# A change to a kernel

A Trainium2 kernel in raw Bass. Each change is traced through the code before it is run; then its result is given, and at the end why.

## The inputs

The reference program's inputs, by name, type and shape:

~~~text
L0_attn_x: float32 [8, 1024, 128]
L0_attn_time_maa_k: float32 [1, 1, 128]
L0_attn_time_maa_v: float32 [1, 1, 128]
L0_attn_time_maa_r: float32 [1, 1, 128]
L0_attn_time_maa_g: float32 [1, 1, 128]
L0_attn_time_decay: float32 [16, 1]
L0_attn_time_faaaa: float32 [16, 1]
L0_attn_Wr: float32 [128, 128]
L0_attn_Wk: float32 [128, 128]
L0_attn_Wv: float32 [128, 128]
L0_attn_Wg: float32 [128, 128]
L0_attn_Wo: float32 [128, 128]
L0_attn_ln_w: float32 [128]
L0_attn_ln_b: float32 [128]
L0_ffn_Wfc_s: float32 [128, 512]
L0_ffn_bfc_s: float32 [512]
L0_ffn_Wproj_s: float32 [512, 128]
L0_ffn_bproj_s: float32 [128]
L0_ffn_Wr: float32 [128, 8]
L0_ffn_Wfc: float32 [8, 128, 512]
L0_ffn_bfc: float32 [8, 512]
L0_ffn_Wproj: float32 [8, 512, 128]
L0_ffn_bproj: float32 [8, 128]
~~~

## The kernel

This version passes the check below. Parts that the changes do not touch are left out, as marked.

~~~python
import concourse.bass as bass
from concourse import mybir
from contextlib import ExitStack
F32 = mybir.dt.float32
F16 = mybir.dt.float16
U32 = mybir.dt.uint32
ALU = mybir.AluOpType
ACT = mybir.ActivationFunctionType
AX = mybir.AxisListType
B, T, C = 8, 1024, 128
H, N = 16, 8
P = 128
TOK = 512
Q = TOK // P
TILES = B * T // TOK
PAIRS = TILES // 2
E = 8
EXP = E + 1
HID = 512
J = HID // P
EPS_LN = 1e-5
EPS_GN = 1e-5 * 64
W_SCALE = 2.0 ** 8
X_SCALE = 2.0 ** 8
H_SCALE = 2.0 ** 6
G_SCALE = 2.0 ** 8
FC_DESCALE = 1.0 / (W_SCALE * X_SCALE)
PROJ_DESCALE = 1.0 / (H_SCALE * W_SCALE)
BIAS_DESCALE = 1.0 / (G_SCALE * W_SCALE)
PG = 32
NEWTON = 3
GUESS = 0x5F3759DF
R_, K_, V_, G_, O_ = range(5)
MAA_K, MAA_V, MAA_R, MAA_G, LN_W, LN_B, BFC = range(7)
NB_MAA = MAA_G + 1
NB = BFC + EXP * J
RS = 4
SPLIT_AHEAD = 12
CH = 512
def is_int(t):
    return isinstance(t, int)
def build(nc, x, maa_k, maa_v, maa_r, maa_g, decay, faaaa, wr, wk, wv, wg, wo, ln_w, ln_b,
          wfc_s, bfc_s, wproj_s, bproj_s, w_router, wfc, bfc, wproj, bproj, out):
    ctx = ExitStack()
    with ctx:
        def sb(name, shape, dt=F32):
            return ctx.enter_context(nc.sbuf_tensor(name, shape, dt))
        def sem(name):
            return ctx.enter_context(nc.semaphore(name))
# ... lines 50 to 70 left out
        WORK = 16400
        work = sb("work", [P, WORK])
        cut_at = [0]
        def cut(n, dt=F32):
            words = n if dt == F32 else n // 2
            a = cut_at[0]
            cut_at[0] += words
            assert cut_at[0] <= WORK, cut_at
            v = work[:, a:a + words]
            return v if dt == F32 else v.bitcast(dt)
        xn = cut(TOK)
        xT = [cut(TOK + 1) for _ in range(2)]
# ... lines 83 to 86 left out
        kch = [cut(TOK) for _ in range(2)]
        rch = [cut(TOK) for _ in range(2)]
        kv = [cut(TOK) for _ in range(2)]
        S_AT = cut_at[0]
# ... lines 91 to 94 left out
        S = [cut(TOK + 2) for _ in range(N)]
        rS = [cut(TOK) for _ in range(RS)]
        uk = cut(TOK)
        ruk = cut(TOK)
        woraw, prow_rest = (cut(C) for _ in range(2))
        prow_rest = prow_rest[0:NB - NB_MAA, :]
# ... lines 101 to 109 left out
        A_END = cut_at[0]
# ... lines 111 to 163 left out
        bank = [ctx.enter_context(nc.psum_tensor(f"bank{i}", [P, 512], F32)) for i in range(8)]
        s = {n: sem(n) for n in (
            "params_in other_params_in wexp_in x_first_in x_other_in x_second_in x_rest_in out_done "
            "const pool_set setup_t setup_ev late_t late_ev bias_zero bias_hi g3_zero late_lo decay_ps decay_e decay_r wvrep_done xt0_zero split_s split_hi split_lo "
            "a_sum a_sq a_ve a_rstd a_nm a_nmr a_xn a_xT_ps a_xT a_edge a_xx a_mix a_k_ps a_r_ps a_g_ps a_k a_uk a_r a_g "
            "a_vrep a_kv a_carry a_scan a_rs a_sel a_yev a_vt a_ruk a_rk_ps a_rk a_yu a_yT a_y "
            "g_s g_yc g_sq g_v g_ve g_hv g_shift g_guess g_newton g_yn b_ynT b_zT b_zz b_o b_ost b_omv b_ove b_ors b_dd b_x1 "
            "b_xst b_xmv b_xve b_xrs b_xn2 b_xn2T b_xh b_xl b_lg b_mx b_lgd b_ex b_se b_rse b_pr b_top b_tix "
# ... lines 172 to 176 left out
        def tile_of(res, t):
            return res[:, bass.ts(t, TOK)]
        def chunk_of(res, t, q):
            return res[:, bass.ds(t * TOK + q * P, P)]
        def fc(e):
            return 2 * e
        def proj(e):
            return 2 * e + 1
        def w_hi(i):
            return wexp[:, i * CH:i * CH + CH // 2].bitcast(F16)
        def w_lo(i):
            return wexp[:, i * CH + CH // 2:(i + 1) * CH].bitcast(F16)
        def w_stage(i):
            return wexp[:, (i + 1) * CH:(i + 2) * CH]
        def chunks_at(e):
            return range(SPLIT_AHEAD + e, min(SPLIT_AHEAD + e + 1, 2 * EXP))
        def wait_past(eng, name, value):
            if not isinstance(value, int) or value > 0:
                eng.wait_ge(s[name], value)
        def wait_apart(eng, name, value):
            if not isinstance(value, int):
                eng.to_reg(value)
            eng.wait_ge(s["const"], 1)
            eng.wait_ge(s[name], value)
        block = ctx.enter_context(nc.Block())
        @block.sync
        def _(sp):
# ... lines 204 to 211 left out
            sp.dma_start(dcol[:, 1:2], faaaa).then_inc(s["params_in"], 16)
            sp.dma_start(xd[:, 0, Q:2 * Q, :], xv[:, 0, Q:2 * Q, :]).then_inc(s["x_other_in"], 16)
            sp.dma_start(woraw, wo).then_inc(s["other_params_in"], 16)
            for r, m in ((LN_W, ln_w), (LN_B, ln_b)):
# ... lines 216 to 227 left out
            for b in range(1, B):
                sp.dma_start(xd[:, b, :, :], xv[:, b, :, :]).then_inc(s["x_second_in" if b == 1 else "x_rest_in"], 16)
            for e in range(EXP):
                sp.dma_start(w_stage(fc(e)), wfc[e] if e < E else wfc_s).then_inc(s["wexp_in"], 16)
                src = wproj[e] if e < E else wproj_s
                sp.dma_start(w_stage(proj(e)).rearrange("p (j c) -> p j c", c=C),
                             src.rearrange("(j p) c -> p j c", p=P)).then_inc(s["wexp_in"], 16)
# ... lines 235 to 241 left out
        N_PARAMS = 16 * (4 + 4 + 2)
        N_OTHER_PARAMS = 16 * (1 + 2 + 2 + 1 + 3 * 2)
        @block.gpsimd
        def _(pool):
# ... lines 246 to 249 left out
            pool.iota(iota8[:, :], pattern=[[1, E]], base=0, channel_multiplier=0,
                      allow_small_or_imprecise_dtypes=True).then_inc(s["const"], 1)
            for i in range(2):
                pool.memset(gates[i][:, :, E:EXP], PROJ_DESCALE).then_inc(s["const"], 1)
# ... lines 254 to 266 left out
            def rsqrt(var, ve, rs, eps, s_in, n_in, s_ve, s_rs, t):
                wait_apart(pool, s_in, n_in)
                pool.tensor_scalar(ve, var, 1.0, eps, ALU.mult, ALU.add).then_inc(s[s_ve], 1)
                pool.wait_ge(s[s_ve], t + 1)
                pool.tensor_tensor(rs, ve, neghalf[:, :], ALU.pow).then_inc(s[s_rs], 1)
            def variance(mv):
                return mv.rearrange("p (q two) -> p q two", two=2)[:, :, 1]
            def a_nm(t):
                wait_past(pool, "a_xn", Q * t)
                wait_apart(pool, "a_sum", Q * t + Q)
                pool.tensor_scalar(anm, asum, -1.0 / C, 0.0, ALU.mult, ALU.add).then_inc(s["a_nm"], 1)
            def a_rstd(t):
                wait_apart(pool, "a_sq", Q * t + Q)
                pool.tensor_scalar(ave, asq, 1.0 / C, EPS_LN, ALU.mult, ALU.add).then_inc(s["a_ve"], 1)
                pool.wait_ge(s["a_ve"], t + 1)
                pool.tensor_tensor(ars, ave, neghalf[:, :], ALU.pow).then_inc(s["a_rstd"], 1)
                pool.wait_ge(s["a_rstd"], t + 1)
                pool.tensor_tensor(anmr, anm, ars, ALU.mult).then_inc(s["a_nmr"], 1)
            def a_shift(t, par, pair):
                pool.wait_ge(s["a_xT"], t + 1)
                if par:
                    pool.wait_ge(s["a_edge"], pair + 1)
                pool.tensor_tensor(xx, xT[par][:, 0:TOK], xT[par][:, 1:TOK + 1], ALU.subtract).then_inc(s["a_xx"], 1)
            def a_rs(t, par, m):
                n = N * t + m
                pool.wait_ge(s["a_sel"], n + 1)
                if m == 0:
                    pool.wait_ge(s["a_r"], t + 1)
                pool.wait_ge(s["a_scan"], n + 1)
                pool.tensor_tensor(rS[m % RS], S[m][:, 0:TOK], rch[par], ALU.mult).then_inc(s["a_rs"], 1)
            def a_ruk(t, par):
                wait_past(pool, "a_rk_ps", t)
                pool.wait_ge(s["a_r"], t + 1)
                pool.wait_ge(s["a_uk"], t + 1)
                pool.tensor_tensor(ruk, uk, rch[par], ALU.mult).then_inc(s["a_ruk"], 1)
            def a_tile(pair, par):
                t = 2 * pair + par
                last, ending = (is_int(t) and v for v in (t == TILES - 1, t >= TILES - 2))
                for m in range(N):
                    if m == 7 and not ending:
                        a_shift(t + 2, par, pair + 1)
                    if m == 7 and not last:
                        a_ruk(t + 1, 1 - par)
                    if last and m in (2, 4, 5, 6):
                        g_piece(0, 2 if m == 2 else m - 1, 0)
                    a_rs(t, par, m)
                    if m == 1 and not ending:
                        a_nm(t + 2)
                    if m == 4 and not ending:
                        a_rstd(t + 2)
            def g_piece(u, e, up):
                if e == 2:
                    wait_apart(pool, "g_v", u + 1)
                    pool.tensor_scalar(gve, v64, 1.0 / N, EPS_GN, ALU.mult, ALU.add).then_inc(s["g_ve"], 1)
                    wait_apart(pool, "g_ve", u + 1)
                    pool.tensor_scalar(ghv, gve, -0.5, 0.0, ALU.mult, ALU.add).then_inc(s["g_hv"], 1)
                if 3 <= e < 3 + NEWTON:
                    n = 4 * NEWTON * u + 4 * (e - 3)
                    if e == 3:
                        pool.wait_ge(s["g_guess"], u + 1)
                        pool.wait_ge(s["g_hv"], u + 1)
                    else:
                        pool.wait_ge(s["g_newton"], n)
                    pool.tensor_tensor(gsq, grs, grs, ALU.mult).then_inc(s["g_newton"], 1)
                    pool.wait_ge(s["g_newton"], n + 1)
                    pool.tensor_tensor(gtm, gsq, ghv, ALU.mult).then_inc(s["g_newton"], 1)
                    wait_apart(pool, "g_newton", n + 2)
                    pool.tensor_scalar(gtf, gtm, 1.0, 1.5, ALU.mult, ALU.add).then_inc(s["g_newton"], 1)
                    pool.wait_ge(s["g_newton"], n + 3)
                    pool.tensor_tensor(grs, grs, gtf, ALU.mult).then_inc(s["g_newton"], 1)
                if e == 3 + NEWTON and not (is_int(u) and u == 0):
                    wait_past(pool, "b_ynT", u - 1)
                    pool.wait_ge(s["g_newton"], 4 * NEWTON * (u + 1))
                    pool.tensor_tensor(yn[up].rearrange("p (h m) -> p h m", m=N),
                                       yc.rearrange("p (h m) -> p h m", m=N),
                                       grs.unsqueeze(2).to_broadcast([P, Q * H, N]), ALU.mult).then_inc(s["g_yn"], 1)
            def b_gate(u):
                pool.wait_ge(s["b_zT"], u + 1)
                pool.tensor_tensor(zz, zT, tile_of(gres, u), ALU.mult).then_inc(s["b_zz"], 1)
            def b_ors(u):
                rsqrt(variance(omv), ove, ors, EPS_LN, "b_omv", Q * u + Q, "b_ove", "b_ors", u)
            def b_x1(u):
                pool.wait_ge(s["b_dd"], Q * u + Q)
                pool.tensor_tensor(tile_of(xres, u), tile_of(xres, u), dd, ALU.add).then_inc(s["b_x1"], 1)
            def b_xrs(u):
                rsqrt(variance(xmv), xve, xrs, EPS_LN, "b_xmv", Q * u + Q, "b_xve", "b_xrs", u)
            def f_rs(t):
                rsqrt(variance(fmv), fve, frs, EPS_LN, "f_mv", Q * t + Q, "f_ve", "f_rs", t)
            def f_out(t):
                pool.wait_ge(s["f_dd"], Q * t + Q)
                wait_past(pool, "out_done", 16 * t)
                pool.tensor_tensor(ob, tile_of(xres, t), dd2, ALU.add).then_inc(s["f_ob"], 1)
            def b_hi(t, g, j, par):
                n = J * g + j
                if j == 0:
                    pool.wait_ge(s["b_proj"], g + 1)
                wait_apart(pool, "b_gelu", n + 1)
                pool.tensor_scalar(hh[par][j], h32[j], H_SCALE, 0.0, ALU.mult, ALU.add).then_inc(s["b_hi"], 1)
            def b_piece(u, e):
                first = is_int(u) and u == 0
                if e == 2 and not first:
                    b_gate(u)
                if e == 3:
                    b_ors(u)
                if e == 4 and not first:
                    b_x1(u)
                if e == 5:
                    b_xrs(u)
            def f_piece(t, e):
                if e == 1:
                    f_rs(t)
                if e == 2:
                    f_out(t)
            def b_tile(t, tp):
                for e in range(EXP):
                    for j in range(J):
                        b_hi(t, EXP * t + e, j, (EXP * tp + e) % 2)
                    if is_int(t) and t == 0 and e == 0:
                        for n in range(3, 3 + NEWTON + 1):
                            g_piece(1, n, 1)
                    if not is_int(t) or t + 1 < TILES:
                        b_piece(t + 1, e)
                    if not is_int(t) or t > 0:
                        f_piece(t - 1, e)
                    if not is_int(t) or t + 2 < TILES:
                        g_piece(t + 2, e, tp)
            pool.wait_ge(s["const"], 7)
            a_nm(0)
            a_rstd(0)
            pool.wait_ge(s["xt0_zero"], 1)
            a_shift(0, 0, 0)
            a_nm(1)
            a_rstd(1)
            a_ruk(0, 0)
            pool.wait_ge(s["a_mix"], 4)
            a_shift(1, 1, 0)
            a_tile(0, 0)
            a_tile(0, 1)
            with pool.Fori(1, PAIRS - 1) as i:
                a_tile(i, 0)
                a_tile(i, 1)
            a_tile(PAIRS - 1, 0)
            a_tile(PAIRS - 1, 1)
            for e in range(EXP):
                b_piece(0, e)
            g_piece(1, 2, 1)
            b_tile(0, 0)
            b_tile(1, 1)
            with pool.Fori(1, PAIRS - 1) as i:
                b_tile(2 * i, 0)
                b_tile(2 * i + 1, 1)
            b_tile(TILES - 2, 0)
            b_tile(TILES - 1, 1)
            for e in range(EXP):
                f_piece(TILES - 1, e)
        @block.scalar
        def _(act):
            def copy(o, i):
                return act.activation(o, i, ACT.Copy)
            def a_xT(t, par):
                act.wait_ge(s["a_xT_ps"], t + 1)
                copy(xT[par][:, 1:TOK + 1], bkA[:, :]).then_inc(s["a_xT"], 1)
                if par:
                    wait_past(act, "a_xT", t)
                    copy(xT[1][:, 0:1], xT[0][:, TOK:TOK + 1]).then_inc(s["a_edge"], 1)
            def a_sum(t):
                if not is_int(t) or t > 0:
                    wait_apart(act, "a_nm", t)
                for q in range(Q):
                    act.activation(xn[:, q * P:(q + 1) * P], chunk_of(xres, t, q), ACT.Copy, accum_out=asum[:, q:q + 1])\
                       .then_inc(s["a_sum"], 1)
            def a_sq(t):
                wait_past(act, "a_ve", t)
                wait_apart(act, "a_nm", t + 1)
                for q in range(Q):
                    act.activation(xn[:, q * P:(q + 1) * P], chunk_of(xres, t, q), ACT.Square, bias=anm[:, q:q + 1],
                                   accum_out=asq[:, q:q + 1]).then_inc(s["a_sq"], 1)
            def a_xn(t):
                if not is_int(t):
                    act.to_reg(t)
                    act.to_reg(t + 1)
                act.wait_ge(s["const"], 1)
                wait_past(act, "a_xT_ps", t)
                act.wait_ge(s["a_nmr"], t + 1)
                for q in range(Q):
                    act.activation(xn[:, q * P:(q + 1) * P], chunk_of(xres, t, q), ACT.Identity,
                                   bias=anmr[:, q:q + 1], scale=ars[:, q:q + 1]).then_inc(s["a_xn"], 1)
            def split(i):
                if i == 0:
                    act.wait_ge(s["wexp_in"], 16 * 2 * EXP)
                else:
                    act.wait_ge(s["split_lo"], i)
                act.activation(w_hi(i), w_stage(i), ACT.Copy, scale=W_SCALE).then_inc(s["split_hi"], 1)
            def a_k(t, par):
                act.wait_ge(s["a_k_ps"], t + 1)
                copy(kch[par], bkC[:, :]).then_inc(s["a_k"], 1)
                wait_past(act, "a_ruk", t)
                act.activation(uk, bkC[:, :], ACT.Copy, scale=ucol[:, 0:1]).then_inc(s["a_uk"], 1)
            def a_r(t, par):
                act.wait_ge(s["a_r_ps"], t + 1)
                copy(rch[par], bkB[:, :]).then_inc(s["a_r"], 1)
            def a_g(t):
                act.wait_ge(s["a_g_ps"], t + 1)
                act.activation(tile_of(gres, t), bkD[:, :], ACT.Gelu).then_inc(s["a_g"], 1)
            def a_rk(t):
                act.wait_ge(s["a_rk_ps"], t + 1)
                wait_past(act, "a_yu", t)
                copy(rk, bkB[:, 0:Q * H]).then_inc(s["a_rk"], 1)
            def a_yev(t, b):
                act.wait_ge(s["a_sel"], N * t + N // 2 * (b + 1) + RS)
                copy(ych[b], bkY[b][:, :]).then_inc(s["a_yev"], 1)
            def a_tile(t, par, first, last, ending):
                if last:
                    g_piece(0, 1)
                a_rk(t)
                if not first:
                    a_yev(t - 1, 1)
                if not ending:
                    if is_int(t):
                        if t == 0:
                            act.wait_ge(s["x_second_in"], 16)
                        else:
                            act.wait_ge(s["x_rest_in"], 16 * (B - 2))
                    a_sum(t + 2)
                    a_sq(t + 2)
                if t == TILES - 2 if is_int(t) else False:
                    split(0)
                if last:
                    split(1)
                    split(2)
                a_yev(t, 0)
                if last:
                    split(3)
                if not last:
                    a_k(t + 1, 1 - par)
                if not ending:
                    a_xn(t + 2)
                if not last:
                    a_r(t + 1, 1 - par)
                if not ending:
                    a_xT(t + 2, par)
                if not last:
                    a_g(t + 1)
            def g_piece(u, e):
                if e == 1:
                    act.wait_ge(s["g_yc"], u + 1)
                    act.activation(sq, yc, ACT.Square).then_inc(s["g_sq"], 1)
            def b_piece(u, e, up):
                if e == 1:
                    act.wait_ge(s["b_ynT"], u + 1)
                    act.activation(zT, bkX[:, :], ACT.Identity, bias=pcol[:, LN_B:LN_B + 1],
                                   scale=pcol[:, LN_W:LN_W + 1]).then_inc(s["b_zT"], 1)
                if e == 6:
                    act.wait_ge(s["b_xn2T"], u + 1)
                    act.activation(xh[up], bkX[:, :], ACT.Copy, scale=X_SCALE).then_inc(s["b_xh"], 1)
                if e == 8:
                    act.wait_ge(s["b_lgd"], u + 1)
                    act.activation(ex, lg, ACT.Exp, scale=FC_DESCALE).then_inc(s["b_ex"], 1)
            def b_g3T(u):
                act.wait_ge(s["b_gT"], u + 1)
                copy(g3T, bkX[0:3 * PG, :]).then_inc(s["b_g3T"], 1)
            def b_bias(u, up):
                wait_past(act, "f_dd", Q * (u - 1))
                act.wait_ge(s["b_bias"], u + 1)
                act.activation(acc[up], bkZ[:, :], ACT.Copy, scale=BIAS_DESCALE).then_inc(s["b_acc"], 1)
            def b_gelu(g, e, j):
                n = J * g + j
                act.wait_ge(s["b_fc"], n + 1)
                act.wait_ge(s["b_lo"], n + 1)
                act.activation(h32[j], bkF[j][:, :], ACT.Gelu_apprx_tanh, bias=pcol[:, BFC + e * J + j:BFC + e * J + j + 1],
                               scale=FC_DESCALE).then_inc(s["b_gelu"], 1)
            def b_tile(t, tp):
                for e in range(EXP):
                    for j in range(J):
                        b_gelu(EXP * t + e, e, j)
                    if e == 0:
                        b_g3T(t)
                        b_bias(t, tp)
                    if is_int(t) and t == 0:
                        for i in chunks_at(e):
                            split(i)
                    if not is_int(t) or t + 1 < TILES:
                        b_piece(t + 1, e, 1 - tp)
                    if not is_int(t) or t + 2 < TILES:
                        g_piece(t + 2, e)
            act.wait_ge(s["x_first_in"], 16)
            a_sum(0)
            a_sq(0)
            a_xn(0)
            a_xT(0, 0)
            act.wait_ge(s["decay_ps"], 1)
            act.activation(dexp[:, 0:1], bkV[0][:, 0:1], ACT.Exp).then_inc(s["decay_e"], 1)
            copy(ucol[:, :], bkV[0][:, 1:2]).then_inc(s["decay_r"], 1)
            act.wait_ge(s["decay_e"], 1)
            act.activation(wcol[:, :], dexp[:, 0:1], ACT.Exp, scale=-1.0).then_inc(s["decay_r"], 1)
            act.wait_ge(s["setup_t"], 1)
            copy(pcol[:, 0:NB_MAA], bkV[1][:, 0:NB_MAA]).then_inc(s["setup_ev"], 1)
            for n in range(4):
                act.wait_ge(s["setup_t"], n + 2)
                copy(wt[:, n, :], bank[n][:, 0:C]).then_inc(s["setup_ev"], 1)
            act.wait_ge(s["x_other_in"], 16)
            a_sum(1)
            a_sq(1)
            a_xn(1)
            a_k(0, 0)
            a_r(0, 0)
            a_g(0)
            act.wait_ge(s["other_params_in"], N_OTHER_PARAMS)
            act.activation(bps[:, :], bprow[:, :], ACT.Copy, scale=W_SCALE).then_inc(s["late_ev"], 1)
            act.activation(wrt_hi[:, :], wrt[:, :], ACT.Copy, scale=W_SCALE).then_inc(s["late_ev"], 1)
            act.wait_ge(s["late_t"], 1)
            copy(wt[:, O_, :], bank[0][:, 0:C]).then_inc(s["late_ev"], 1)
            act.wait_ge(s["late_t"], 2)
            copy(pcol[:, NB_MAA:NB], bank[1][:, 0:NB - NB_MAA]).then_inc(s["late_ev"], 1)
            a_xT(1, 1)
            a_tile(0, 0, True, False, False)
            a_tile(1, 1, False, False, False)
            with act.Fori(1, PAIRS - 1) as i:
                a_tile(2 * i, 0, False, False, False)
                a_tile(2 * i + 1, 1, False, False, False)
            a_tile(TILES - 2, 0, False, False, True)
            a_tile(TILES - 1, 1, False, True, True)
            split(4)
            b_piece(0, 1, 0)
            split(5)
            split(6)
            a_yev(TILES - 1, 1)
            for i in range(7, 10):
                split(i)
            b_piece(0, 6, 0)
            g_piece(1, 1)
            split(10)
            b_piece(0, 8, 0)
            split(11)
            b_tile(0, 0)
            b_tile(1, 1)
            with act.Fori(1, PAIRS - 1) as i:
                b_tile(2 * i, 0)
                b_tile(2 * i + 1, 1)
            b_tile(TILES - 2, 0)
            b_tile(TILES - 1, 1)
        @block.vector
        def _(dve):
            def sub_scale(o, i, mean, rstd):
                return dve.tensor_scalar(o, i, mean, rstd, ALU.subtract, ALU.mult)
            dve.memset(xT[0][:, 0:1], 0.0).then_inc(s["xt0_zero"], 1)
            dve.memset(kv[0][:, 0:1], 0.0).then_inc(s["a_sel"], RS)
            dve.memset(kv[0][:, 1:2], 0.0).then_inc(s["b_lo"], J)
            dve.memset(kv[0][:, 2:3], 0.0).then_inc(s["b_proj"], 2)
            dve.memset(kv[0][:, 3:4], 0.0).then_inc(s["b_comb"], 2 * Q)
            def a_mix(t, par, n, col):
                if n == 0:
                    dve.wait_ge(s["a_xx"], t + 1)
                if n:
                    wait_past(dve, ("a_k_ps", "a_r_ps", "a_g_ps")[n - 1], t)
                dve.scalar_tensor_tensor(out=(xmix_v[par], xmix_k, xmix_r, xmix_g)[n], in0=xx, scalar=pcol[:, col:col + 1],
                                         in1=xT[par][:, 1:TOK + 1], op0=ALU.mult, op1=ALU.add).then_inc(s["a_mix"], 1)
            MIX = (MAA_V, MAA_K, MAA_R, MAA_G)
            MIX_AT = (1, 2, 3, 5)
            def a_kv(t, par, m):
                n = N * t + m
                dve.wait_ge(s["a_vrep"], n + 1)
                if m == 0:
                    dve.wait_ge(s["a_k"], t + 1)
                dve.tensor_tensor(kv[m % 2], bkV[m % 2][:, :], kch[par], ALU.mult).then_inc(s["a_kv"], 1)
                if par:
                    dve.wait_ge(s["a_rs"], n - N + 1)
                    dve.tensor_copy(S[m][:, 0:1], S[m][:, TOK:TOK + 1]).then_inc(s["a_carry"], 1)
                else:
                    wait_past(dve, "a_rs", n - N + 1)
                    dve.memset(S[m][:, 0:1], 0.0).then_inc(s["a_carry"], 1)
            def a_scan(t, m):
                n = N * t + m
                dve.wait_ge(s["a_kv"], n + 1)
                dve.wait_ge(s["a_carry"], n + 1)
                dve.tensor_tensor_scan(S[m][:, 1:TOK + 1], wcol[:, 0:1].to_broadcast([P, TOK]), kv[m % 2],
                                       S[m][:, 0:1], ALU.mult, ALU.add).then_inc(s["a_scan"], 1)
            def split(i):
                dve.wait_ge(s["split_hi"], i + 1)
                dve.scalar_tensor_tensor(out=w_lo(i), in0=w_stage(i), scalar=W_SCALE, in1=w_hi(i),
                                         op0=ALU.mult, op1=ALU.subtract).then_inc(s["split_lo"], 1)
            def a_yu(t):
                dve.wait_ge(s["a_vt"], t + 1)
                dve.wait_ge(s["a_rk"], t + 1)
                dve.tensor_tensor(tile_of(yres, t).rearrange("p (h m) -> p h m", m=N),
                                  bkA[:, :].rearrange("p (h m) -> p h m", m=N),
                                  rk.unsqueeze(2).to_broadcast([P, Q * H, N]), ALU.mult).then_inc(s["a_yu"], 1)
            def a_y(t):
                dve.wait_ge(s["a_yu"], t + 1)
                for b in range(2):
                    dve.wait_ge(s["a_yT"], 2 * t + b + 1)
                    y = tile_of(yres, t).rearrange("p (q h b g) -> p q h b g", h=H, b=2, g=4)[:, :, :, b, :]
                    ps = (bkC, bkD)[b][:, :].rearrange("p (q g h) -> p q h g", g=4, h=32)[:, :, 0:H, :]
                    dve.tensor_tensor(y, ps, y, ALU.add).then_inc(s["a_y"], 1)
            def a_tile(t, par):
                first, last, ending = (is_int(t) and v for v in (t == 0, t == TILES - 1, t >= TILES - 2))
                for m in range(N):
                    a_kv(t, par, m)
                    if m in MIX_AT and not last:
                        n = MIX_AT.index(m)
                        a_mix(t + 1, 1 - par, n, MIX[n])
                    if m == 4 and not first:
                        a_y(t - 1)
                    if m == 4 and ending and not last:
                        split(0)
                    if last:
                        if m in (0, 2, 3):
                            g_piece(0, (m + 1) // 2)
                        if m in (3, 5, 6):
                            split(m - 2 if m == 3 else m - 3)
                        if m == 7:
                            g_yn0()
                    if m == (5 if last else 6):
                        a_yu(t)
                    a_scan(t, m)
            def stats(src, st, mv, s_st, s_mv, t):
                for q in range(Q):
                    dve.bn_stats(st[:, 6 * q:6 * q + 6], src(q)).then_inc(s[s_st], 1)
                wait_apart(dve, s_st, Q * t + Q)
                for q in range(Q):
                    dve.bn_aggr(mv[:, 2 * q:2 * q + 2], st[:, 6 * q:6 * q + 6]).then_inc(s[s_mv], 1)
            def normalise(dst, src, mv, rs, s_out):
                for q in range(Q):
                    sub_scale(dst[:, q * P:(q + 1) * P], src(q), mv[:, 2 * q:2 * q + 1],
                              rs[:, q:q + 1]).then_inc(s[s_out], 1)
            def per_expert(a):
                return a.rearrange("p (q e) -> p q e", e=E)
            def gates_part(g):
                return g3.rearrange("p (q g e) -> p q g e", g=3, e=PG)[:, :, g, 0:EXP]
            def over_experts(a):
                return a.unsqueeze(2).to_broadcast([P, Q, E])
            def g_piece(u, e):
                y3 = tile_of(yres, u).rearrange("p (h m) -> p h m", m=N)
                if e == 0:
                    dve.tensor_reduce(s64, y3, AX.X, ALU.add).then_inc(s["g_s"], 1)
                    wait_past(dve, "g_yn", u)
                    dve.wait_ge(s["g_s"], u + 1)
                    dve.scalar_tensor_tensor(out=yc.rearrange("p (h m) -> p h m", m=N),
                                             in0=s64.unsqueeze(2).to_broadcast([P, Q * H, N]), scalar=-1.0 / N,
                                             in1=y3, op0=ALU.mult, op1=ALU.add).then_inc(s["g_yc"], 1)
                if e == 1:
                    dve.wait_ge(s["g_sq"], u + 1)
                    dve.tensor_reduce(v64, sq.rearrange("p (h m) -> p h m", m=N), AX.X, ALU.add).then_inc(s["g_v"], 1)
                if e == 2:
                    dve.wait_ge(s["g_ve"], u + 1)
                    dve.tensor_scalar(gshift, gve.bitcast(U32), 1, None, ALU.logical_shift_right)\
                       .then_inc(s["g_shift"], 1)
                    dve.wait_ge(s["g_shift"], u + 1)
                    dve.tensor_scalar(grs.bitcast(U32), gshift, -1.0, float(GUESS), ALU.mult, ALU.add)\
                       .then_inc(s["g_guess"], 1)
            def g_yn0():
                dve.wait_ge(s["g_newton"], 4 * NEWTON)
                dve.tensor_tensor(yn[0].rearrange("p (h m) -> p h m", m=N), yc.rearrange("p (h m) -> p h m", m=N),
                                  grs.unsqueeze(2).to_broadcast([P, Q * H, N]), ALU.mult).then_inc(s["g_yn"], 1)
            def b_zz0():
                dve.wait_ge(s["b_zT"], 1)
                dve.tensor_tensor(zz, zT, tile_of(gres, 0), ALU.mult).then_inc(s["b_zz"], 1)
            def b_x10():
                dve.wait_ge(s["b_dd"], Q)
                dve.tensor_tensor(tile_of(xres, 0), tile_of(xres, 0), dd, ALU.add).then_inc(s["b_x1"], 1)
# ... lines 727 to 801 left out
            def b_lo(g, j, par):
                n = J * g + j
                dve.wait_ge(s["b_hi"], n + 1)
                dve.scalar_tensor_tensor(out=hl[par][j], in0=h32[j], scalar=H_SCALE, in1=hh[par][j],
                                         op0=ALU.mult, op1=ALU.subtract).then_inc(s["b_lo"], 1)
            def b_comb(t, g, e, tp, par):
                dve.wait_ge(s["b_proj"], g + 1 + 2)
                if e == 0:
                    dve.wait_ge(s["b_acc"], t + 1)
                for q in range(Q):
                    a = acc[tp][:, q * P:(q + 1) * P]
                    dve.wait_ge(s["b_comb"], Q * g + q + 1 - Q + 2 * Q)
                    dve.scalar_tensor_tensor(out=a, in0=bkP[par][:, q * P:(q + 1) * P],
                                             scalar=gates[tp][:, q, e:e + 1], in1=a,
                                             op0=ALU.mult, op1=ALU.add).then_inc(s["b_comb"], 1)
            def f_stats(t, tp):
                dve.wait_ge(s["b_comb"], Q * EXP * (t + 1) + 2 * Q)
                stats(lambda q: acc[tp][:, q * P:(q + 1) * P], fst, fmv, "f_st", "f_mv", t)
            def f_norm(t, tp):
                dve.wait_ge(s["f_rs"], t + 1)
                wait_past(dve, "f_ob", t)
                normalise(dd2, lambda q: acc[tp][:, q * P:(q + 1) * P], fmv, frs, "f_dd")
            def b_tile(t, tp):
                for e in range(EXP):
# ... lines 826 to 829 left out
                    if e:
                        b_comb(t, g - 1, e - 1, tp, 1 - par)
                    if is_int(t) and t == 0:
                        for i in chunks_at(e):
                            split(i)
# ... lines 835 to 845 left out
            for n in range(2):
                a_mix(0, 0, n, MIX[n])
            dve.wait_ge(s["setup_ev"], 5)
            for m in range(N):
                src = wt[:, V_, :].rearrange("p (h m) -> p h m", m=N)[:, :, m:m + 1].to_broadcast([P, H, N])
                dve.tensor_copy(wvrep[:, m, :].rearrange("p (h n) -> p h n", n=N), src).then_inc(s["wvrep_done"], 1)
            for n in range(2, 4):
                a_mix(0, 0, n, MIX[n])
            dve.wait_ge(s["decay_r"], 2)
            a_tile(0, 0)
            dve.wait_ge(s["late_ev"], 2)
            dve.scalar_tensor_tensor(out=wrt_lo[:, :], in0=wrt[:, :], scalar=W_SCALE, in1=wrt_hi[:, :],
                                     op0=ALU.mult, op1=ALU.subtract).then_inc(s["late_lo"], 1)
            low = slice(2 * PG, 3 * PG)
            dve.scalar_tensor_tensor(out=bps[low, :], in0=bprow[low, :], scalar=W_SCALE, in1=bps[low, :],
                                     op0=ALU.mult, op1=ALU.subtract).then_inc(s["late_lo"], 1)
            a_tile(1, 1)
            with dve.Fori(1, PAIRS - 1) as i:
                a_tile(2 * i, 0)
                a_tile(2 * i + 1, 1)
            a_tile(TILES - 2, 0)
            a_tile(TILES - 1, 1)
            split(4)
            dve.memset(g3, 0.0).then_inc(s["g3_zero"], 1)
# ... lines 870 to 900 left out
        def _(pe):
            def mm(o, lhsT, rhs, start=True, stop=True, **k):
                return pe.matmul(o, lhsT, rhs, start=start, stop=stop, **k)
            pe.wait_ge(s["const"], 7)
# ... lines 905 to 911 left out
            for n in range(4):
                pe.transpose(bank[n][:, 0:C], wraw[n], ident[:, :]).then_inc(s["setup_t"], 1)
            def a_T(t):
                pe.wait_ge(s["a_xn"], Q * t + Q)
                wait_past(pe, "a_yu", t - 1)
                for q in range(Q):
                    i = pe.transpose(bkA[:, q * P:(q + 1) * P], xn[:, q * P:(q + 1) * P], ident[:, :])
                i.then_inc(s["a_xT_ps"], 1)
            def a_k(t):
                pe.wait_ge(s["a_mix"], 4 * t + 2)
                wait_past(pe, "a_y", 2 * t - 2)
                mm(bkC[:, :], wt[:, K_, :], xmix_k).then_inc(s["a_k_ps"], 1)
            def a_r(t):
                pe.wait_ge(s["a_mix"], 4 * t + 3)
                wait_past(pe, "a_rk", t)
                mm(bkB[:, :], wt[:, R_, :], xmix_r).then_inc(s["a_r_ps"], 1)
            def a_g(t):
                pe.wait_ge(s["a_mix"], 4 * t + 4)
                mm(bkD[:, :], wt[:, G_, :], xmix_g).then_inc(s["a_g_ps"], 1)
            def a_vrep(t, par, m, lead):
                if not lead:
                    pe.wait_ge(s["a_kv"], N * t + m - 1)
                mm(bkV[m % 2][:, :], wvrep[:, m, :], xmix_v[par]).then_inc(s["a_vrep"], 1)
            def a_sel(t, m):
                if m % 4 == 0:
                    wait_past(pe, "a_yev", 2 * t - 1 + m // 4)
                pe.wait_ge(s["a_rs"], N * t + m + 1)
                g = 32 * (m % 4)
                mm(bkY[m // 4][g:g + 32, :], sel[:, :], rS[m % RS]).then_inc(s["a_sel"], 1)
            def a_vtok(t, par, last):
                pe.wait_ge(s["a_xT"], t + 1 if last else t + 2)
                for q in range(Q):
                    i = mm(bkA[:, q * P:(q + 1) * P], xmix_v[par][:, q * P:(q + 1) * P], wt[:, V_, :])
                i.then_inc(s["a_vt"], 1)
            def a_rk(t):
                pe.wait_ge(s["a_ruk"], t + 1)
                for q in range(Q):
                    i = mm(bkB[:, q * H:(q + 1) * H], ruk[:, q * P:(q + 1) * P], sel[:, 0:H])
                i.then_inc(s["a_rk_ps"], 1)
            def a_yT(t):
                for b in range(2):
                    pe.wait_ge(s["a_yev"], 2 * t + b + 1)
                    if not is_int(t) or t + 1 < TILES:
                        pe.wait_ge(s["a_g" if b else "a_uk"], t + 2)
                    for q in range(Q):
                        i = pe.transpose((bkC, bkD)[b][:, q * P:(q + 1) * P], ych[b][:, q * P:(q + 1) * P],
                                         ident[:, :])
                    i.then_inc(s["a_yT"], 1)
            def a_tile(t, par, first, last, ending):
                for m in range(N):
                    if m + 2 < N:
                        a_vrep(t, par, m + 2, False)
                    elif not last:
                        a_vrep(t + 1, 1 - par, m + 2 - N, False)
                    if m >= 2:
                        a_sel(t, m - 2)
                    elif not first:
                        a_sel(t - 1, m + N - 2)
                    if m == 1:
                        a_rk(t)
                    if m == 2 and not first:
                        a_yT(t - 1)
                    if m == 3:
                        a_vtok(t, par, last)
                    if m == 5 and not last:
                        a_k(t + 1)
                    if m == 6 and not last:
                        a_r(t + 1)
                    if m == 7 and not ending:
                        a_T(t + 2)
                    if m == 7 and not last:
                        a_g(t + 1)
            def b_piece(u, e, up):
                if e == 1:
                    wait_past(pe, "b_g3T", u)
                    pe.wait_ge(s["g_yn"], u + 1)
                    for q in range(Q):
                        i = pe.transpose(bkX[:, q * P:(q + 1) * P], yn[up][:, q * P:(q + 1) * P], ident[:, :])
                    i.then_inc(s["b_ynT"], 1)
                if e == 2:
                    wait_past(pe, "b_acc", u)
                    pe.wait_ge(s["b_zz"], u + 1)
                    for q in range(Q):
                        i = mm(bkZ[:, q * P:(q + 1) * P], zz[:, q * P:(q + 1) * P], wt[:, O_, :])
                    i.then_inc(s["b_o"], 1)
                if e == 6:
                    pe.wait_ge(s["b_xn2"], Q * u + Q)
                    for q in range(Q):
                        i = pe.transpose(bkX[:, q * P:(q + 1) * P], xn2[:, q * P:(q + 1) * P], ident[:, :])
                    i.then_inc(s["b_xn2T"], 1)
                if e == 7:
                    pe.wait_ge(s["b_xl"], u + 1)
                    for q in range(Q):
                        xs = slice(q * P, (q + 1) * P)
                        o = bkZ[:, q * E:(q + 1) * E]
                        mm(o, xh[up][:, xs], wrt_lo[:, :], True, False)
                        mm(o, xl[up][:, xs], wrt_hi[:, :], False, False)
                        i = mm(o, xh[up][:, xs], wrt_hi[:, :], False, True)
                    i.then_inc(s["b_lg"], 1)
            def b_gT(u, up):
                pe.wait_ge(s["b_g3"], 3 * u + 3)
                for q in range(Q):
                    i = pe.transpose(bkX[0:3 * PG, q * P:(q + 1) * P], g3[:, 3 * PG * q:3 * PG * (q + 1)], ident[:, :])
                i.then_inc(s["b_gT"], 1)
            def b_bias(u):
                pe.wait_ge(s["b_g3T"], u + 1)
                for q in range(Q):
                    i = mm(bkZ[:, q * P:(q + 1) * P], g3T[:, q * P:(q + 1) * P], bps[:, :])
                i.then_inc(s["b_bias"], 1)
            def b_fc(g, e, up, lead):
                if is_int(g) and g < EXP:
                    pe.wait_ge(s["split_lo"], fc(e) + 1)
                for j in range(J):
                    if not lead:
                        pe.wait_ge(s["b_gelu"], J * (g - 1) + j + 1)
                    js = slice(j * P, (j + 1) * P)
                    mm(bkF[j][:, :], w_lo(fc(e))[:, js], xh[up], True, False)
                    mm(bkF[j][:, :], w_hi(fc(e))[:, js], xl[up], False, False)
                    mm(bkF[j][:, :], w_hi(fc(e))[:, js], xh[up], False, True).then_inc(s["b_fc"], 1)
            def b_proj(g, e, par):
                if is_int(g) and g < EXP:
                    pe.wait_ge(s["split_lo"], proj(e) + 1)
                pe.wait_ge(s["b_lo"], J * (g + 1) + J)
                pe.wait_ge(s["b_comb"], Q * (g + 1))
                for q in range(Q):
                    o = bkP[par][:, q * P:(q + 1) * P]
                    qs = slice(q * P, (q + 1) * P)
                    for j in range(J):
                        js = slice(j * P, (j + 1) * P)
                        mm(o, hl[par][j][:, qs], w_hi(proj(e))[:, js], j == 0, False)
                        mm(o, hh[par][j][:, qs], w_lo(proj(e))[:, js], False, False)
                        i = mm(o, hh[par][j][:, qs], w_hi(proj(e))[:, js], False, j == J - 1)
                i.then_inc(s["b_proj"], 1)
            def b_tile(t, tp):
                last = is_int(t) and t + 1 == TILES
                for e in range(EXP):
                    g = EXP * t + e
                    if not last and e != 2:
                        b_piece(t + 1, e, 1 - tp)
                    if e == 0:
                        b_gT(t, tp)
                    if e + 1 < EXP:
                        b_fc(g + 1, e + 1, tp, False)
                    elif not last:
                        b_fc(g + 1, 0, 1 - tp, False)
                    if e == 0:
                        b_bias(t)
                    if not last and e == 2:
                        b_piece(t + 1, e, 1 - tp)
                    b_proj(g, e, (EXP * tp + e) % 2)
            pe.wait_ge(s["setup_ev"], 5)
            pe.wait_ge(s["decay_r"], 2)
            a_k(0)
            pe.wait_ge(s["wvrep_done"], N)
            a_vrep(0, 0, 0, True)
            a_vrep(0, 0, 1, True)
            a_r(0)
            a_g(0)
            pe.wait_ge(s["other_params_in"], N_OTHER_PARAMS)
            pe.transpose(bank[0][:, 0:C], woraw, ident[:, :]).then_inc(s["late_t"], 1)
            pe.transpose(bank[1][:, 0:NB - NB_MAA], prow_rest, ident[0:NB - NB_MAA, 0:NB - NB_MAA])\
              .then_inc(s["late_t"], 1)
            pe.wait_ge(s["late_ev"], 4)
            a_T(1)
            a_tile(0, 0, True, False, False)
            a_tile(1, 1, False, False, False)
            with pe.Fori(1, PAIRS - 1) as i:
                a_tile(2 * i, 0, False, False, False)
                a_tile(2 * i + 1, 1, False, False, False)
            a_tile(TILES - 2, 0, False, False, True)
            a_tile(TILES - 1, 1, False, True, True)
            pe.wait_ge(s["a_rk"], TILES)
            b_piece(0, 1, 0)
            a_sel(TILES - 1, N - 2)
            a_sel(TILES - 1, N - 1)
            pe.wait_ge(s["a_yu"], TILES)
            b_piece(0, 2, 0)
            a_yT(TILES - 1)
            b_piece(0, 6, 0)
            pe.wait_ge(s["a_y"], 2 * TILES)
            b_piece(0, 7, 0)
            b_fc(0, 0, 0, True)
            b_tile(0, 0)
            b_tile(1, 1)
            with pe.Fori(1, PAIRS - 1) as i:
                b_tile(2 * i, 0)
                b_tile(2 * i + 1, 1)
            b_tile(TILES - 2, 0)
            b_tile(TILES - 1, 1)
_INS = ['L0_attn_x', 'L0_attn_time_maa_k', 'L0_attn_time_maa_v', 'L0_attn_time_maa_r', 'L0_attn_time_maa_g',
        'L0_attn_time_decay', 'L0_attn_time_faaaa', 'L0_attn_Wr', 'L0_attn_Wk', 'L0_attn_Wv', 'L0_attn_Wg',
        'L0_attn_Wo', 'L0_attn_ln_w', 'L0_attn_ln_b', 'L0_ffn_Wfc_s', 'L0_ffn_bfc_s', 'L0_ffn_Wproj_s',
        'L0_ffn_bproj_s', 'L0_ffn_Wr', 'L0_ffn_Wfc', 'L0_ffn_bfc', 'L0_ffn_Wproj', 'L0_ffn_bproj']
_OUT = (8, 1024, 128)
def kernel(**inputs):
    import numpy as _np
    import concourse.bacc as _bacc
    from concourse.bass_utils import run_bass_kernel_spmd as _run
    nc = _bacc.Bacc("TRN2", target_bir_lowering=False, num_devices=1)
    arrays, args = {}, []
    for name in _INS:
        a = _np.ascontiguousarray(inputs[name])
        arrays[f"in_{name}"] = a
        args.append(nc.dram_tensor(f"in_{name}", a.shape, mybir.dt.from_np(a.dtype), kind="ExternalInput").ap())
    args.append(nc.dram_tensor("out_0", _OUT, F32, kind="ExternalOutput").ap())
# ... lines 1117 to 1120 left out
~~~

## The check

Each version is built for the chip and then run in the instruction-level simulator with its race detector on. The run must end, and the outputs must be finite and agree with the reference within bounds. A version can fail by a data race, a semaphore race, a deadlock, NaN or inf, wrong values, a read of memory that it has not written, or a refusal by the build. The simulator fills memory that was never written with NaN and refuses most reads of bytes that still belong to an earlier tile.

## Change 1, to the kernel above

~~~diff
--- before.py
+++ after.py
@@ -622,7 +622,7 @@
                 dve.scalar_tensor_tensor(out=(xmix_v[par], xmix_k, xmix_r, xmix_g)[n], in0=xx, scalar=pcol[:, col:col + 1],
                                          in1=xT[par][:, 1:TOK + 1], op0=ALU.mult, op1=ALU.add).then_inc(s["a_mix"], 1)
             MIX = (MAA_V, MAA_K, MAA_R, MAA_G)
-            MIX_AT = (1, 2, 3, 5)
+            MIX_AT = (2, 3, 5, 7)
             def a_kv(t, par, m):
                 n = N * t + m
                 dve.wait_ge(s["a_vrep"], n + 1)
~~~

### Trace

1. The diff has one hunk, in the vector block. `MIX_AT = (1, 2, 3, 5)` becomes `(2, 3, 5, 7)`. This moves the four `a_mix(t + 1, ...)` calls of each `a_tile` on VectorE: V from m=1 to 2, K from 2 to 3, R from 3 to 5, G from 5 to 7. Touched: reads of `xx`, `xT[1-par]` and `pcol`; writes of `xmix_v[1-par]`, `xmix_k`, `xmix_r` and `xmix_g`; semaphore `a_mix` (its total is unchanged); waits on `a_xx`, `a_k_ps`, `a_r_ps` and `a_g_ps`. No shapes, banks or space change.

2. Count of `a_mix`. `n = MIX_AT.index(m)` still gives 0, 1, 2, 3 in rising m, so the order V, K, R, G holds. After tile t's calls the total is 4(t+2). The waits `4 * t + 2`, `+ 3`, `+ 4` keep their meaning.

3. Does the delay close a cycle with TensorE? Take t=0. At PE m=5, `a_vrep(0, 7)` comes before `a_k(1)`, which waits for `a_mix` 6. K is now at DVE m=3, which needs only `a_vrep` 4, issued at PE m=1. PE m=6 has `a_r(1)` waiting for 7. R is at DVE m=5, which needs `a_vrep` 6 from PE m=3. PE m=7 has `a_g(1)` waiting for 8. G is at DVE m=7 behind `a_kv(0, 7)`, which needs `a_vrep` 8 from PE m=5. Every producer precedes its waiter.

4. Other waits ahead of G. The carry at m=7 waits on the previous tile's `a_rs`. At m=6 `a_yu(t)` needs `a_vt` t+1 (PE m=3) and `a_rk` t+1. G itself waits for `a_g_ps` t+1, done in the previous tile. A middle trip t=6 shifts every number equally; at t=15 `not last` drops the calls. No deadlock appears.

5. Is V ready for TensorE? `a_vrep(t + 1, 0)` at PE m=6 follows `a_k(t+1)`, which waited for `a_mix` 4t+6 and so covers V. Closed.

6. Outputs. `xmix_k`, `xmix_r` and `xmix_g` are rewritten only after `wait_past(dve, ("a_k_ps", "a_r_ps", "a_g_ps")[n - 1], t)`. `xmix_v` has two halves, and V's rewrite of the half last used by tile t-1 now comes later, behind `a_yu(t-1)`, which waited for `a_vt`. Closed.

7. Inputs: `xx` is a single buffer. GpSimd rewrites it in `a_shift(t + 2, par, pair + 1)` at Pool m=7, before `a_rs(t, par, 7)`. Does that write wait until G of tile t+1 has read `xx`? Its own waits are `a_xT` >= t+3 and, for odd tiles, `a_edge`. Neither names `a_mix`, so the protection must come through a chain.

8. Chain through Pool order: before it stands `a_rs(t, par, 6)`, waiting `a_scan` 8t+7, which is the scan of m=6. With G at m=5 that scan followed the read. Now G is at m=7, after that scan.

9. Chain through `a_xT`. ScalarE's `a_xT(t+2)` follows `a_r(t+1)` and waits for `a_xT_ps` t+3. That comes from PE `a_T(t + 2)` at m=7. Before it stand `a_r(t+1)` (`a_mix` 4t+7: V, K, R only), `a_vrep(t+1, 1)` (`a_kv` 8t+8, the product of m=7, ahead of G in DVE order), and `a_sel(t, 5)` (`a_rs` of m=5). `a_T` also waits for `a_yu` t+1, at DVE m=6. Only `a_g(t + 1)` waits for G's count 4t+8, and it is placed after `a_T`.

10. With numbers at t=0: `a_shift(2, 0, 1)` can start once `a_xT` is 3, and everything behind that needs `a_mix` at most 7. G of tile 1 raises it to 8. The write of `xx` and the read `in0=xx` are therefore unordered. The initial calls show the guard that is needed: `pool.wait_ge(s["a_mix"], 4)` stands before `a_shift(1, 1, 0)`. The Trainium skill says engines run in parallel and meet only through semaphores, so no hardware order fills the gap.

11. Is `xT` also hit? G reads `xT[1-par]`, while `a_xT(t+2, par)` writes `xT[par]`, or the edge column of `xT[1]` when par is 1, in which case G reads `xT[0]` beside a mere read. The next write to `xT[1-par]` is `a_xT(t+3)`, whose `a_T(t+3)` follows `a_g(t+1)` on PE. Closed.

12. Weighing: no deadlock and no count fault. The unordered pair on `xx` exists in every tile with t < 14, first in tile 0. Timing may often put G first, since the shift waits through a transpose and a copy, so values could survive; the race detector judges ordering, however. The forecast is a data race on `xx` between GpSimd's shift and VectorE's G mix.

Verdict before the run: it fails with a data race (chance of passing: 4 in 100).

### Result

The version failed with a data race.

~~~text
RaceCondition: Single-core race (core 0)
WRITE(work) without proper synchronization with prior op READ(work) which is DVE instruction #45, but this WRITE is only synchronized with DVE instructions through #43.
Prior Instruction I-3267 : DVE TensorScalarPtr wait:S[a_g_ps]>=1 out=[dt.float32@work_set+3074:[[16400, 128], [1, 512]]] in=[dt.float32@work_set+1538:[[16400, 128], [1, 512]], dt.float32@pcol_set+3:[[42, 128], [1, 1]], dt.float32@work_set+1026:[[16400, 128], [1, 512]]] op0=AluOpType.mult reverse0=False op1=AluOpType.add reverse1=False apply_transpose=False is_tensor_scalar_addr=False is_scalar_tensor_tensor=True is_tensor_tensor_scan=False negate_second_output=False  update:S[a_mix]++1
Current Instruction I-213 :  PL TensorTensor wait:S[a_xT]>=3 out=[dt.float32@work_set+1538:[[16400, 128], [1, 512]]] in=[dt.float32@work_set+512:[[16400, 128], [1, 512]], dt.float32@work_set+513:[[16400, 128], [1, 512]]] op=AluOpType.subtract  update:S[a_xx]++1
~~~

## Trying a fix

Steps 7 to 10 found this fault. The message confirms step 10: DVE #45, the G mix waiting `a_g_ps` >= 1, reads `xx` (work+1538), while the PL subtract behind `a_xT` >= 3 writes it, ordered only through DVE #43. The repair owes `a_shift(t)` a wait for `a_mix` 4t.

~~~diff
--- before.py
+++ after.py
@@ -284,4 +284,5 @@
                 pool.tensor_tensor(anmr, anm, ars, ALU.mult).then_inc(s["a_nmr"], 1)
             def a_shift(t, par, pair):
+                wait_past(pool, "a_mix", 4 * t)
                 pool.wait_ge(s["a_xT"], t + 1)
                 if par:
~~~

Four mixes per tile make 4t the count after G of tile t-1, the last reader of `xx`; V of tile t needs the new `a_xx`, so the count cannot run ahead. The new risk is a cycle: Pool now holds the shift, and `a_ruk(t + 1)` behind it, until G at DVE m=7. G needs `a_vrep` 8t+8, the earlier `a_g_ps` and only older `a_rs` counts, so none closes. The largest index gives 60, which is reached. Left-out reuse of `work` remains a small doubt. Chance of passing: 91 in 100.

The patched version passed the check.

The pass bears out the cause and shows no cycle from the new wait; the patched version was not run on a chip. It cures the fault: the count 4t is the one G of tile t-1 reaches. For tile 1 it repeats the existing `pool.wait_ge(s["a_mix"], 4)`. The moved mixes stay; given up is the overlap of the shift, and of Pool work behind it, with G. By the code, issuing `a_g(t + 1)` before `a_T(t + 2)` would also give the order.

## Why change 1 failed

The deciding rule is the Trainium skill's: engines run in parallel and meet only through semaphores. Before the change, G at m=5 preceded both `a_yu`, which `a_T` awaits, and the m=6 scan, which Pool's `a_rs` awaits ahead of the shift. These protected the read with no wait that named `a_mix`. A chip lacks the order too; corrupted values there are not run.

The trace in hindsight. The forecast was right, for the right cause. Steps 8 to 10 decided it, and they hold. Step 6 is thin: `a_vt` covers `a_vtok`, while the last `a_vrep` read of that half is covered by the `a_vrep` wait in `a_kv` at m=7, before the next tile's V. The failing run settles the `xx` doubt at tile 0, and the patched version, which keeps the new `MIX_AT`, ran to its end. Whether values would have changed is not run. No deciding step rested on left-out lines.

To carry over. When a reader of a single buffer is moved later on its engine, take the next writer's waits, with those that stand before it on its own engine, and follow each back to the last reader instruction it covers. A count that includes only the earlier readers does not protect the moved one.
